# Low-rank conditioned projection, top-two MoE, conditional gated FFN, expert-choice MoE

A Trainium2 kernel in raw Bass, and a series of changes to it. Each change is traced through the code, then its result is given.

Five engine streams run side by side and are ordered only by semaphores; `link` makes the vector engine wait for its own preceding instruction. The first part projects 1,024 tokens with a low-rank conditional term, routes each to two of eight experts, and packs the assignments into blocks of 128 rows through one-hot matmuls. `run_blocks` then pipelines transpose, up, ReLU and down over `groups` of four blocks, with the bank pairs 0/1, 2/3, 4/5 and 6/7 alternating by block parity. The second part adds the weighted rows to `x`, runs a gated network whose weights are picked per batch entry, and finds a score threshold for each expert by nine counting steps. A last loop builds 256 row indices per expert, gathers those rows, applies the expert and adds its scaled result into `out` by accumulating DMA.

## The inputs

The reference program's inputs, by name, type and shape:

~~~text
x: float32 [8, 128, 128]
cond_8: float32 [8, 8]
L0_cond_W_base: float32 [128, 128]
L0_cond_b_base: float32 [128]
L0_cond_As: float32 [8, 16, 128]
L0_cond_Bs: float32 [8, 128, 16]
L0_ffn_router_w: float32 [8, 128]
L0_ffn_w1: float32 [8, 512, 128]
L0_ffn_b1: float32 [8, 512]
L0_ffn_w2: float32 [8, 128, 512]
L0_ffn_b2: float32 [8, 128]
L1_cond_W_up: float32 [8, 256, 128]
L1_cond_b_up: float32 [8, 256]
L1_cond_W_gate: float32 [8, 256, 128]
L1_cond_b_gate: float32 [8, 256]
L1_cond_W_down: float32 [8, 128, 256]
L1_cond_b_down: float32 [8, 128]
L1_ffn_Wg: float32 [128, 8]
L1_ffn_W1: float32 [8, 128, 512]
L1_ffn_b1: float32 [8, 512]
L1_ffn_W2: float32 [8, 512, 128]
L1_ffn_b2: float32 [8, 128]
~~~

## The kernel

This version passes the check below.

~~~python
from contextlib import ExitStack
import numpy as np
import concourse.bass as bass
from concourse import mybir
P = 128
T, C = 1024, 128
NC = T // P
E = 8
R = 16
F = 512
NF = F // P
H = 256
K = 2
LORA_SCALE = 32.0 / R
RING = 4
NB = K * T // P + E - 1
MIN_GROUPS = K * T // P // RING
MAX_GROUPS = -(-NB // RING)
NBP = MAX_GROUPS * RING
CAP = 256
NH = CAP // P
PAD = 4096
ROW = C + E
NJ = 8
STEPS = 9
NEG = -3.0e38
F32 = mybir.dt.float32
BF16 = mybir.dt.bfloat16
I32 = mybir.dt.int32
U32 = mybir.dt.uint32
ALU = mybir.AluOpType
ACT = mybir.ActivationFunctionType
AX = mybir.AxisListType
_WIDTHS = [("ident", P), ("tri", P), ("iota", P), ("rev", E), ("pcol", 1), ("blk0", E), ("lt", E * E),
           ("dval", K * NC), ("cval", NC), ("digits", STEPS * NJ)]
_AT, _n = {}, 0
for _name, _w in _WIDTHS:
    _AT[_name] = (_n, _n + _w)
    _n += _w
CONSTS = _n
WU, WG, WD, BU, BG, BD = 0, H, 2 * H, 3 * H, 3 * H + 2, 3 * H + 4
CW = 3 * H + 5
def constants():
    t = np.zeros((P, CONSTS), np.float32)
    p = np.arange(P)
    def put(name, v):
        a, b = _AT[name]
        t[:, a:b] = v
    put("ident", np.eye(P))
    put("tri", p[:, None] < p[None, :])
    put("iota", p[None, :])
    put("rev", E - np.arange(E)[None, :])
    put("pcol", p[:, None])
    put("blk0", P * np.arange(E)[None, :])
    e = np.arange(E)
    put("lt", (e[None, :] < e[:, None]).reshape(1, -1))
    k, c = np.meshgrid(np.arange(K), np.arange(NC), indexing="ij")
    put("dval", (P * c + T * k - PAD).reshape(1, -1))
    put("cval", P * np.arange(NC)[None, :])
    put("digits", (np.arange(NJ)[None, :] * 0.5 / NJ ** np.arange(STEPS)[:, None]).reshape(1, -1))
    return t
def adaln_moe(nc, xT, x, lora_a, lora_b, w_base, b_base, cond_rep, cond_row, router, w1, b1, w2, b2,
              cond_w, gate_w, v1, c1, v2, c2b, consts, out):
    with ExitStack() as ctx:
        def sb(name, shape, dt=F32):
            return ctx.enter_context(nc.sbuf_tensor(name, shape, dt))
        def sem(name):
            return ctx.enter_context(nc.semaphore(name))
        rows0 = nc.dram_tensor("rows0", (T, C), F32).ap()
        rows1 = nc.dram_tensor("rows1", (T, ROW), F32).ap()
        picked = nc.dram_tensor("picked", (K * T, C), F32).ap()
        bank = [ctx.enter_context(nc.psum_tensor(f"bank{i}", [P, 512], F32)) for i in range(8)]
        xT_sb = sb("xT_sb", [P, T])
        x_sb = sb("x_sb", [P, NC, C])
        a_sb = sb("a_sb", [P, E * R])
        b_sb = sb("b_sb", [P, C])
        wb_sb = sb("wb_sb", [P, C])
        bb_sb = sb("bb_sb", [P, 1])
        cr_sb = sb("cr_sb", [P, NC])
        crow = sb("crow", [1, NC, E])
        rt_sb = sb("rt_sb", [P, E])
        w1_sb = sb("w1_sb", [P, E * F])
        b1_sb = sb("b1_sb", [P, E * F])
        w2_sb = sb("w2_sb", [P, E * NF * C])
        b2_sb = sb("b2_sb", [P, E * C])
        cw_sb = sb("cw_sb", [P, NC, CW])
        gw_sb = sb("gw_sb", [P, E])
        v1_sb = sb("v1_sb", [P, E, F])
        c1_sb = sb("c1_sb", [P, E * NF])
        v2_sb = sb("v2_sb", [P, E, NF, C])
        c2b_sb = sb("c2b_sb", [P, E, C])
        cst = sb("cst", [P, CONSTS])
        b1_row = v1_sb[0:1].rearrange("p e f -> p (e f)")
        b2_row = v2_sb[0:1, 0:2].rearrange("p e f c -> p (e f c)")
        c2b_row = v2_sb[0:1, 2:4].rearrange("p e f c -> p (e f c)")
        def const(name):
            a, b = _AT[name]
            return cst[:, a:b]
        tri = sb("tri", [P, P], BF16)
        iota = sb("iota", [P, P], BF16)
        ones = sb("ones", [P, P], BF16)
        cr2 = sb("cr2", [P, NC])
        hs = sb("hs", [P, T])
        cT = sb("cT", [P, T])
        c_tok = sb("c_tok", [P, NC, C])
        lg = sb("lg", [P, NC, E])
        lg2 = sb("lg2", [P, NC, E])
        eq = sb("eq", [P, NC, E])
        top = sb("top", [P, K, NC])
        mr = sb("mr", [P, NC])
        sel = sb("sel", [P, K, NC, E])
        mask = sb("mask", [P, NC, E], BF16)
        nbig = sb("nbig", [P, E, E])
        nblk = sb("nblk", [P, E])
        before = sb("before", [P, E, E])
        cblk = sb("cblk", [P, E])
        cinc = sb("cinc", [P, E])
        base = sb("base", [P, E])
        pos = sb("pos", [P, NC, E])
        psel = sb("psel", [P, K, NC, E])
        posk = sb("posk", [P, K * NC], I32)
        blk = sb("blk", [P, K * NC], I32)
        loc = sb("loc", [P, K * NC], I32)
        slot1h = sb("slot1h", [P, K * NC, P], BF16)
        blk1h = sb("blk1h", [P, K * NC, NBP], BF16)
        blkv = sb("blkv", [P, K * NC, 2, NBP], BF16)
        idxf = sb("idxf", [P, NBP])
        sidx = sb("sidx", [P, NBP], I32)
        gidx = sb("gidx", [P, NBP], I32)
        bexp = sb("bexp", [1, NBP, E])
        bexf = sb("bexf", [1, NBP])
        bexi = sb("bexi", [1, NBP], I32)
        nall = sb("nall", [1, 1], I32)
        more = sb("more", [1, 1], I32)
        shifted = sb("shifted", [P, NC, E])
        expd = sb("expd", [P, NC, E])
        zsum = sb("zsum", [P, NC])
        dif2 = sb("dif2", [P, NC])
        wt = sb("wt", [P, K, NC])
        den = sb("den", [P, NC])
        den2 = sb("den2", [P, NC])
        xs = sb("xs", [P, RING, C])
        xsT = sb("xsT", [P, 2, P])
        hb = sb("hb", [P, 2, F])
        hT = sb("hT", [P, 2, F])
        y0 = sb("y0", [P, NBP, C])
        got = b1_sb[:, 0:K * NC * C].rearrange("p (k c d) -> p k c d", k=K, c=NC)
        xa = hs[:].rearrange("p (c d) -> p c d", c=NC)
        x1 = c_tok
        carg = sb("carg", [1, NC, E])
        cmax = sb("cmax", [1, NC])
        cexp = sb("cexp", [1, NC], I32)
        x1T = sb("x1T", [P, 2, P])
        su = sb("su", [P, 2, 2, P])
        hid = sb("hid", [P, 2, 2, P])
        dT = cT
        row = sb("row", [P, NC, ROW])
        th = sb("th", [P, NC, E])
        sc = sb("sc", [P, NC, E])
        tau = sb("tau", [P, E])
        thr = sb("thr", [P, NJ, E])
        cmp_ = sb("cmp", [P, NC, NJ * E], BF16)
        reach = sb("reach", [P, NJ, E])
        gteq = sb("gteq", [P, 2, NC * E], BF16)
        ngt = sb("ngt", [P, E])
        pe_ = sb("pe_", [P, NC, E])
        pg_ = sb("pg_", [P, NC, E])
        pos1 = sb("pos1", [P, NC, E])
        posi = sb("posi", [P, NC * E], I32)
        half = sb("half", [P, NC * E], I32)
        loc1 = sb("loc1", [P, NC * E], I32)
        one1 = slot1h[:].rearrange("p (r c) s -> p r c s", r=2)
        hlf1h = sb("hlf1h", [P, NC * E, NH], BF16)
        hlfv = sb("hlfv", [P, NC, E, 2, NH], BF16)
        idx1 = sb("idx1", [P, E * NH], I32)
        xg = sb("xg", [P, E * NH, ROW])
        xgT = sb("xgT", [P, 2, CAP])
        h1T = b1_sb[:, K * NC * C:].rearrange("p (r f s) -> p r f s", r=2, f=NF)
        yb = sb("yb", [P, 2, NH, C])
        y1 = sb("y1", [P, 2, NH, C])
        in_cond, in_const, in_w1, in_w2, in_x, in_cw = (sem(n) for n in (
            "in_cond", "in_const", "in_w1", "in_w2", "in_x", "in_cw"))
        in_gw, in_v, in_rows, spread = sem("in_gw"), sem("in_v"), sem("in_rows"), sem("spread")
        dve = sem("dve_steps")
        consts_ready = sem("consts_ready")
        cexp_ready = sem("cexp_ready")
        lora_h, lora_s, proj, cT_ready, logits = (sem(n) for n in (
            "lora_h", "lora_s", "proj", "cT_ready", "logits"))
        c_turned, c_tok_ready, rows0_written = sem("c_turned"), sem("c_tok_ready"), sem("rows0_written")
        mask_ready, prefix, onehots, slots = (sem(n) for n in ("mask_ready", "prefix", "onehots", "slots"))
        idx_ready, bexp_ready, shift_ready, exp_ready = (sem(n) for n in (
            "idx_ready", "bexp_ready", "shift_ready", "exp_ready"))
        gathered = [sem(f"gathered_{q}") for q in range(RING)]
        x_turned, xsT_ready, h_ready, hb_ready, h_turned, hT_ready, y_ready, y_kept, scattered, xa_ready = (
            sem(n) for n in ("x_turned", "xsT_ready", "h_ready", "hb_ready", "h_turned", "hT_ready",
                             "y_ready", "y_kept", "scattered", "xa_ready"))
        got_in = [sem(f"got_in_{h}") for h in range(2)]
        x1_ready, x1_turned, x1T_ready, upgate, silu_ready, hid_ready, down, dT_ready = (sem(n) for n in (
            "x1_ready", "x1_turned", "x1T_ready", "upgate", "silu_ready", "hid_ready", "down", "dT_ready"))
        d_turned, row_ready, logits1, tanh_ready, sc_ready, rows1_written, out_init = (sem(n) for n in (
            "d_turned", "row_ready", "logits1", "tanh_ready", "sc_ready", "rows1_written", "out_init"))
        cmp_ready, counted, gteq_ready, prefix1, onehot1, slots1, idx1_ready = (sem(n) for n in (
            "cmp_ready", "counted", "gteq_ready", "prefix1", "onehot1", "slots1", "idx1_ready"))
        gathered1 = [sem(f"gathered1_{e}") for e in range(E)]
        added = [sem(f"added_{e}") for e in range(E)]
        xg_turned, xgT_ready, h1_ready, h1T_ready, y1_ready, y1_kept, y1_sent = (sem(n) for n in (
            "xg_turned", "xgT_ready", "h1_ready", "h1T_ready", "y1_ready", "y1_kept", "y1_sent"))
        N_COND, N_CONST = 6, 3
        AHEAD = 3
        def run_blocks(eng, groups, stages):
            def step(k, q, first, last=0):
                for i, stage in enumerate(stages):
                    if stage and first >= i >= last:
                        stage(k - i, (q - i) % RING, first - i)
            for k in range(RING):
                step(k, k, k)
            with eng.Fori(1, groups) as g:
                for q in range(RING):
                    step(RING * g + q, q, NBP)
            for j in range(len(stages) - 1):
                step(groups * RING + j, j, NBP, last=j + 1)
        block = ctx.enter_context(nc.Block())
        @block.sync
        def _(sp):
            def load(dst, src, s):
                sp.dma_start(dst, src).then_inc(s, 16)
            load(xT_sb[:], xT, in_cond)
            load(a_sb[:], lora_a, in_cond)
            load(wb_sb[:], w_base, in_cond)
            load(b_sb[:], lora_b, in_cond)
            load(bb_sb[:], b_base, in_cond)
            load(cr_sb[:], cond_rep, in_cond)
            load(cst[:], consts, in_const)
            load(rt_sb[:], router, in_const)
            load(crow[:].rearrange("o b e -> o (b e)"), cond_row, in_const)
            load(b1_row, b1, in_rows)
            load(b2_row, b2, in_rows)
            load(c2b_row, c2b, in_rows)
            load(w1_sb[:], w1, in_w1)
            load(w2_sb[:], w2, in_w2)
            def load_cond(b):
                e = sp.value_load(cexp[0:1, b:b + 1], min_val=0, max_val=E - 1)
                load(cw_sb[:, b], cond_w[bass.ds(e, 1)].rearrange("o p w -> (o p) w"), in_cw)
            sp.wait_ge(cexp_ready, 1)
            load_cond(0)
            for g in range(2):
                sp.wait_ge(c_tok_ready, g + 1)
                load(rows0.rearrange("(c p) d -> p c d", p=P)[:, 4 * g:4 * g + 4], c_tok[:, 4 * g:4 * g + 4],
                     rows0_written)
            for b in range(1, NC):
                load_cond(b)
            load(gw_sb[:], gate_w, in_gw)
            load(c1_sb[:], c1, in_gw)
            load(x_sb[:], x.rearrange("(c p) d -> p c d", p=P), in_x)
            sp.wait_ge(spread, 3)
            for e in range(0, E):
                sp.wait_ge(x_turned, e + 2)
                load(v1_sb[:, e], v1[:, e * F:(e + 1) * F], in_v)
                load(v2_sb[:, e].rearrange("p f c -> p (f c)"), v2[:, e * NF * C:(e + 1) * NF * C], in_v)
            groups = sp.value_load(more[0:1, 0:1], min_val=0, max_val=MAX_GROUPS - MIN_GROUPS) + MIN_GROUPS
            sp.wait_ge(scattered, groups * (16 * RING))
            for h in range(2):
                for k in range(K):
                    load(got[:, k, 4 * h:4 * h + 4],
                         picked.rearrange("(k c p) d -> k p c d", p=P, k=K)[k, :, 4 * h:4 * h + 4], got_in[h])
            sp.wait_ge(x1_ready, NC)
            load(out.rearrange("(c p) d -> p c d", p=P), x1[:], out_init)
            sp.wait_ge(row_ready, NC)
            sp.wait_ge(sc_ready, 1)
            load(rows1.rearrange("(c p) d -> p c d", p=P), row[:], rows1_written)
        @block.gpsimd
        def _(pool):
            pool.wait_ge(in_rows, 48)
            pool.partition_broadcast(b1_sb[:], b1_row).then_inc(spread, 1)
            pool.partition_broadcast(b2_sb[:], b2_row).then_inc(spread, 1)
            pool.partition_broadcast(c2b_sb[:].rearrange("p e c -> p (e c)"), c2b_row).then_inc(spread, 1)
            pool.wait_ge(idx_ready, 1)
            pool.wait_ge(rows0_written, 32)
            groups = pool.value_load(more[0:1, 0:1], min_val=0, max_val=MAX_GROUPS - MIN_GROUPS) + MIN_GROUPS
            def rows_at(idx, i):
                return bass.IndirectOffsetOnAxis(ap=idx[:, i:i + 1].bitcast(U32), axis=0)
            def gather(b):
                if b >= RING:
                    pool.wait_ge(x_turned, b - RING + 1)
                pool.indirect_dma_start(out=xs[:, b % RING], out_offset=None, in_=rows0,
                                        in_offset=rows_at(gidx, b)).then_inc(gathered[b % RING], 16)
            def scatter(b):
                pool.wait_ge(y_kept, b + 1)
                pool.indirect_dma_start(out=picked, out_offset=rows_at(sidx, b), in_=y0[:, b], in_offset=None,
                                        bounds_check=K * T - 1, oob_is_err=False).then_inc(scattered, 16)
            LAG = 6
            def move_group(g):
                for b in range(RING * g, RING * g + RING):
                    gather(b)
                    if b >= LAG:
                        scatter(b - LAG)
            def move_rest(g):
                def last():
                    for b in range(RING * g - LAG, RING * g):
                        scatter(b)
                if g == MAX_GROUPS:
                    last()
                    return
                with pool.If(groups > g):
                    move_group(g)
                    move_rest(g + 1)
                with pool.Else():
                    last()
            for g in range(MIN_GROUPS):
                move_group(g)
            move_rest(MIN_GROUPS)
            def gather1(e):
                pool.wait_ge(idx1_ready, e + 1)
                for h in range(NH):
                    i = e * NH + h
                    pool.indirect_dma_start(out=xg[:, i], out_offset=None, in_=rows1,
                                            in_offset=rows_at(idx1, i)).then_inc(gathered1[e], 16)
            def add(e):
                pool.wait_ge(y1_kept, e + 1)
                if e:
                    pool.wait_ge(added[e - 1], 16 * NH)
                for h in range(NH):
                    i = e * NH + h
                    pool.indirect_dma_start(out=out, out_offset=rows_at(idx1, i), in_=y1[:, e % 2, h],
                                            in_offset=None, compute_op=ALU.add).then_inc(added[e], 16)
            pool.wait_ge(rows1_written, 16)
            for e in range(AHEAD + 2):
                gather1(e)
            pool.wait_ge(out_init, 16)
            for e in range(E):
                add(e)
                if e + AHEAD + 2 < E:
                    gather1(e + AHEAD + 2)
            pool.wait_ge(added[E - 1], 16 * NH)
        @block.tensor
        def _(pe):
            ident = const("ident")
            pe.wait_ge(in_cond, 16 * N_COND)
            for g in range(2):
                pe.matmul(bank[g][:], a_sb[:], xT_sb[:, 512 * g:512 * g + 512], start=True, stop=True).then_inc(lora_h, 1)
            for g in range(2):
                pe.matmul(bank[2 + g][:], wb_sb[:], xT_sb[:, 512 * g:512 * g + 512], start=True, stop=False)
            for g in range(2):
                pe.wait_ge(lora_s, g + 1)
                pe.matmul(bank[2 + g][:], b_sb[:], hs[:, 512 * g:512 * g + 512], start=False, stop=True).then_inc(proj, 1)
            pe.wait_ge(in_const, 16 * N_CONST)
            for c in range(NC):
                if c % 4 == 0:
                    pe.wait_ge(cT_ready, c // 4 + 1)
                mm = pe.matmul(bank[4][:, E * c:E * c + E], cT[:, P * c:P * c + P], rt_sb[:], start=True, stop=True)
            mm.then_inc(logits, 1)
            for c in range(NC):
                mm = pe.transpose(bank[5 + c // 4][:, P * (c % 4):P * (c % 4) + P], cT[:, P * c:P * c + P], ident)
                if c % 4 == 3:
                    mm.then_inc(c_turned, 1)
            def running_counts(out_ap, m, width):
                pe.matmul(out_ap[:, 0:width], tri[:], m[:, 0:width], start=True, stop=True)
                for d in range(1, NC):
                    pe.matmul(out_ap[:, d * width:NC * width], ones[:], m[:, 0:(NC - d) * width],
                              start=(d == 1), stop=False)
                pe.matmul(out_ap[:, width:NC * width], tri[:], m[:, width:NC * width], start=False, stop=True)
            def totals(out_ap, m, width):
                for c in range(NC):
                    mm = pe.matmul(out_ap, ones[:], m[:, c * width:(c + 1) * width], start=(c == 0), stop=(c == NC - 1))
                return mm
            pe.wait_ge(mask_ready, 1)
            m0 = mask[:].rearrange("p c e -> p (c e)")
            running_counts(bank[7][:, 0:NC * E], m0, E)
            totals(bank[0][:, 0:E], m0, E).then_inc(prefix, 1)
            for i in range(K * NC):
                if i % NC == 0:
                    pe.wait_ge(onehots, i // NC + 1)
                mm = pe.matmul(bank[1][:, 0:2 * NBP], slot1h[:, i], blkv[:, i].rearrange("p v b -> p (v b)"),
                               start=(i == 0), stop=(i == K * NC - 1))
            mm.then_inc(slots, 1)
            pe.wait_ge(bexp_ready, 1)
            groups = pe.value_load(more[0:1, 0:1], min_val=0, max_val=MAX_GROUPS - MIN_GROUPS) + MIN_GROUPS
            pe.wait_ge(in_w1, 16)
            pe.wait_ge(in_w2, 16)
            def turn_x(k, q, n):
                pe.wait_ge(gathered[q], (k - q) * (16 // RING) + 16)
                if n >= 2:
                    pe.wait_ge(xsT_ready, k - 1)
                pe.transpose(bank[q % 2][:, 0:P], xs[:, q], ident).then_inc(x_turned, 1)
            def up(k, q, n):
                e = pe.value_load(bexi[0:1, bass.ds(k, 1)], min_val=0, max_val=E - 1)
                pe.wait_ge(xsT_ready, k + 1)
                if n >= 2:
                    pe.wait_ge(hb_ready, k - 1)
                pe.matmul(bank[2 + q % 2][:], xsT[:, q % 2], w1_sb[:, bass.ds(e * F, F)], start=True,
                          stop=True).then_inc(h_ready, 1)
            def turn_h(k, q, n):
                pe.wait_ge(hb_ready, k + 1)
                if n >= 2:
                    pe.wait_ge(hT_ready, k - 1)
                for f in range(NF):
                    mm = pe.transpose(bank[4 + q % 2][:, P * f:P * f + P], hb[:, q % 2, P * f:P * f + P], ident)
                mm.then_inc(h_turned, 1)
            def down0(k, q, n):
                e = pe.value_load(bexi[0:1, bass.ds(k, 1)], min_val=0, max_val=E - 1)
                pe.wait_ge(hT_ready, k + 1)
                if n >= 2:
                    pe.wait_ge(y_kept, k - 1)
                for f in range(NF):
                    mm = pe.matmul(bank[6 + q % 2][:, 0:C], hT[:, q % 2, P * f:P * f + P],
                                   w2_sb[:, bass.ds(e * (NF * C) + f * C, C)], start=(f == 0), stop=(f == NF - 1))
                mm.then_inc(y_ready, 1)
            run_blocks(pe, groups, [turn_x, up, turn_h, down0])
            pe.wait_ge(in_cw, 16 * NC)
            def turn_x1(b):
                pe.wait_ge(x1_ready, b + 1)
                if b >= 2:
                    pe.wait_ge(x1T_ready, b - 1)
                pe.transpose(bank[b % 2][:, 0:P], x1[:, b], ident).then_inc(x1_turned, 1)
            def up_gate(b):
                pe.wait_ge(x1T_ready, b + 1)
                if b >= 2:
                    pe.wait_ge(hid_ready, b - 1)
                for m in range(4):
                    mm = pe.matmul(bank[2 + b % 2][:, P * m:P * m + P], cw_sb[:, b, P * m:P * m + P], x1T[:, b % 2],
                                   start=True, stop=True)
                mm.then_inc(upgate, 1)
            def down1(b):
                pe.wait_ge(hid_ready, b + 1)
                if b >= 2:
                    pe.wait_ge(dT_ready, b - 1)
                for h in range(2):
                    mm = pe.matmul(bank[4 + b % 2][:, 0:P], cw_sb[:, b, WD + P * h:WD + P * h + P],
                                   hid[:, b % 2, h], start=(h == 0), stop=(h == 1))
                mm.then_inc(down, 1)
            def turn_d(b):
                pe.wait_ge(dT_ready, b + 1)
                if b >= 1:
                    pe.wait_ge(row_ready, b)
                pe.transpose(bank[6][:, 0:P], dT[:, P * b:P * b + P], ident).then_inc(d_turned, 1)
                mm = pe.matmul(bank[7][:, E * b:E * b + E], dT[:, P * b:P * b + P], gw_sb[:], start=True, stop=True)
                return mm
            pe.wait_ge(in_gw, 32)
            for b in range(NC + 3):
                if b < NC:
                    turn_x1(b)
                if 0 <= b - 1 < NC:
                    up_gate(b - 1)
                if 0 <= b - 2 < NC:
                    down1(b - 2)
                if 0 <= b - 3 < NC:
                    mm = turn_d(b - 3)
            mm.then_inc(logits1, 1)
            for s in range(STEPS):
                pe.wait_ge(cmp_ready, s + 1)
                for c in range(NC):
                    mm = pe.matmul(bank[0][:, 0:E * NJ], ones[:], cmp_[:, c], start=(c == 0), stop=(c == NC - 1))
                mm.then_inc(counted, 1)
            pe.wait_ge(gteq_ready, 1)
            running_counts(bank[2][:, 0:NC * E], gteq[:, 0], E)
            running_counts(bank[3][:, 0:NC * E], gteq[:, 1], E)
            totals(bank[4][:, 0:E], gteq[:, 0], E).then_inc(prefix1, 1)
            def find_slots(e):
                pe.wait_ge(onehot1, e + 1)
                if e:
                    pe.wait_ge(idx1_ready, e)
                for c in range(NC):
                    mm = pe.matmul(bank[1][:, 0:2 * NH], one1[:, e % 2, c],
                                   hlfv[:, c, e].rearrange("p v h -> p (v h)"), start=(c == 0), stop=(c == NC - 1))
                mm.then_inc(slots1, 1)
            def turn_xg(e):
                pe.wait_ge(gathered1[e], 16 * NH)
                if e >= 1:
                    pe.wait_ge(xgT_ready, e)
                for h in range(NH):
                    mm = pe.transpose(bank[0][:, P * h:P * h + P], xg[:, e * NH + h, 0:C], ident)
                mm.then_inc(xg_turned, 1)
            def up1(e):
                pe.wait_ge(xgT_ready, e + 1)
                for f in range(NF):
                    g = 2 * (e % 2) + f // 2
                    if f % 2 == 0 and e >= 2:
                        pe.wait_ge(h1T_ready, 4 * (e - 2) + 2 * (f // 2) + 2)
                    mm = pe.matmul(bank[2 + g][:, CAP * (f % 2):CAP * (f % 2) + CAP], v1_sb[:, e, P * f:P * f + P],
                                   xgT[:, e % 2], start=True, stop=True)
                    if f % 2 == 1:
                        mm.then_inc(h1_ready, 1)
            def down_e(e):
                pe.wait_ge(h1T_ready, 4 * (e + 1))
                if e >= 2:
                    pe.wait_ge(y1_ready, e - 1)
                for h in range(NH):
                    for f in range(NF):
                        mm = pe.matmul(bank[6 + e % 2][:, C * h:C * h + C], h1T[:, e % 2, f, P * h:P * h + P],
                                       v2_sb[:, e, f], start=(f == 0), stop=(f == NF - 1))
                mm.then_inc(y1_sent, 1)
            pe.wait_ge(in_v, 16 * 2 * E)
            for e in range(AHEAD):
                find_slots(e)
            turn_xg(0)
            for e in range(E + 1):
                if e < E:
                    up1(e)
                if e + AHEAD < E:
                    find_slots(e + AHEAD)
                if e + 1 < E:
                    turn_xg(e + 1)
                if e >= 1:
                    down_e(e - 1)
        @block.scalar
        def _(act):
            for g in range(2):
                act.wait_ge(proj, g + 1)
                act.activation(cT[:, 512 * g:512 * g + 512], bank[2 + g][:], ACT.Identity, bias=bb_sb[:]).then_inc(cT_ready, 1)
            for g in range(2):
                act.wait_ge(c_turned, g + 1)
                act.activation(c_tok[:, 4 * g:4 * g + 4].rearrange("p c d -> p (c d)"), bank[5 + g][:], ACT.Copy).then_inc(c_tok_ready, 1)
            act.wait_ge(shift_ready, 1)
            act.activation(expd[:], shifted[:], ACT.Exp).then_inc(exp_ready, 1)
            act.activation(den[:], dif2[:], ACT.Exp).then_inc(exp_ready, 1)
            def take_x(k, q, n):
                act.wait_ge(x_turned, k + 1)
                if n >= 2:
                    act.wait_ge(h_ready, k - 1)
                act.activation(xsT[:, q % 2], bank[q % 2][:, 0:P], ACT.Copy).then_inc(xsT_ready, 1)
            def take_h(k, q, n):
                act.wait_ge(h_turned, k + 1)
                if n >= 2:
                    act.wait_ge(y_ready, k - 1)
                act.activation(hT[:, q % 2], bank[4 + q % 2][:], ACT.Relu).then_inc(hT_ready, 1)
            act.wait_ge(bexp_ready, 1)
            groups = act.value_load(more[0:1, 0:1], min_val=0, max_val=MAX_GROUPS - MIN_GROUPS) + MIN_GROUPS
            run_blocks(act, groups, [take_x, None, take_h])
            def take_x1(b):
                act.wait_ge(x1_turned, b + 1)
                if b >= 2:
                    act.wait_ge(upgate, b - 1)
                act.activation(x1T[:, b % 2], bank[b % 2][:, 0:P], ACT.Copy).then_inc(x1T_ready, 1)
            def silu(b):
                act.wait_ge(upgate, b + 1)
                if b >= 2:
                    act.wait_ge(hid_ready, b - 1)
                for h in range(2):
                    ins = act.activation(su[:, b % 2, h], bank[2 + b % 2][:, P * h:P * h + P], ACT.Silu,
                                         bias=cw_sb[:, b, BU + h:BU + h + 1])
                ins.then_inc(silu_ready, 1)
            def take_d(b):
                act.wait_ge(down, b + 1)
                act.activation(dT[:, P * b:P * b + P], bank[4 + b % 2][:, 0:P], ACT.Identity,
                               bias=cw_sb[:, b, BD:BD + 1]).then_inc(dT_ready, 1)
            def take_row(b):
                act.wait_ge(d_turned, b + 1)
                act.activation(row[:, b, 0:C], bank[6][:, 0:P], ACT.Copy).then_inc(row_ready, 1)
            for b in range(NC + 3):
                if b < NC:
                    take_x1(b)
                if 0 <= b - 1 < NC:
                    silu(b - 1)
                if 0 <= b - 2 < NC:
                    take_d(b - 2)
                if 0 <= b - 3 < NC:
                    take_row(b - 3)
            act.wait_ge(logits1, 1)
            act.activation(th[:].rearrange("p c e -> p (c e)"), bank[7][:, 0:NC * E], ACT.Tanh, scale=0.5).then_inc(tanh_ready, 1)
            def take_xg(e):
                act.wait_ge(xg_turned, e + 1)
                if e >= 2:
                    act.wait_ge(h1_ready, 2 * (e - 1))
                act.activation(xgT[:, e % 2], bank[0][:, 0:CAP], ACT.Copy).then_inc(xgT_ready, 1)
            def gelu(e):
                if e >= 2:
                    act.wait_ge(y1_sent, e - 1)
                for f in range(NF):
                    if f % 2 == 0:
                        act.wait_ge(h1_ready, 2 * e + f // 2 + 1)
                    act.activation(h1T[:, e % 2, f], bank[2 + 2 * (e % 2) + f // 2][:, CAP * (f % 2):CAP * (f % 2) + CAP],
                                   ACT.Gelu, bias=c1_sb[:, e * NF + f:e * NF + f + 1]).then_inc(h1T_ready, 1)
            take_xg(0)
            for e in range(E):
                gelu(e)
                if e + 1 < E:
                    take_xg(e + 1)
        @block.vector
        def _(v):
            done = [0]
            def link(ins):
                done[0] = done[0] + 1
                ins.then_inc(dve, 1)
                v.wait_ge(dve, done[0])
            def bc(ap, dim, n):
                return ap.unsqueeze(dim).to_broadcast([*ap.shape[:dim], n, *ap.shape[dim:]])
            def int_sum(out_ap, in_ap):
                with nc.allow_low_precision(reason="integers, exact in float32"):
                    return v.tensor_reduce(out_ap, in_ap, AX.X, ALU.add)
            link(v.memset(ones[:], 1.0))
            v.wait_ge(in_cond, 16 * N_COND)
            link(v.tensor_scalar(cr2[:], cr_sb[:], LORA_SCALE, None, ALU.mult))
            for g in range(2):
                v.wait_ge(lora_h, g + 1)
                v.tensor_tensor(hs[:, 512 * g:512 * g + 512].rearrange("p (c t) -> p c t", t=P),
                                bank[g][:].rearrange("p (c t) -> p c t", t=P),
                                bc(cr2[:, 4 * g:4 * g + 4], 2, P), ALU.mult).then_inc(lora_s, 1)
            v.wait_ge(in_const, 16 * N_CONST)
            v.tensor_copy(tri[:], const("tri"))
            link(v.tensor_copy(iota[:], const("iota")))
            link(v.tensor_reduce(cmax[:], crow[:], AX.X, ALU.max))
            link(v.tensor_tensor(carg[:], crow[:], bc(cmax[:], 2, E), ALU.is_equal))
            link(v.tensor_tensor(carg[:], carg[:], bc(const("rev")[0:1], 1, NC), ALU.mult))
            link(v.tensor_reduce(cmax[:], carg[:], AX.X, ALU.max))
            v.tensor_scalar(cexp[:], cmax[:], -1.0, float(E), ALU.mult, ALU.add).then_inc(cexp_ready, 1)
            v.wait_ge(logits, 1)
            link(v.tensor_copy(lg[:].rearrange("p c e -> p (c e)"), bank[4][:, 0:NC * E]))
            for k in range(K):
                src = (lg, lg2)[k]
                link(v.tensor_reduce(top[:, k], src[:], AX.X, ALU.max))
                link(v.tensor_tensor(eq[:], src[:], bc(top[:, k], 2, E), ALU.is_equal))
                link(v.tensor_tensor(eq[:], eq[:], bc(const("rev"), 1, NC), ALU.mult))
                link(v.tensor_reduce(mr[:], eq[:], AX.X, ALU.max))
                link(v.tensor_tensor(sel[:, k], eq[:], bc(mr[:], 2, E), ALU.is_equal))
                if k == 0:
                    link(v.scalar_tensor_tensor(lg2[:], sel[:, 0], NEG, lg[:], ALU.mult, ALU.add))
            v.tensor_tensor(mask[:], sel[:, 0], sel[:, 1], ALU.add).then_inc(mask_ready, 1)
            v.tensor_tensor(dif2[:], top[:, 1], top[:, 0], ALU.subtract)
            v.tensor_tensor(shifted[:], lg[:], bc(top[:, 0], 2, E), ALU.subtract).then_inc(shift_ready, 1)
            v.wait_ge(prefix, 1)
            link(v.tensor_tensor(nbig[:], bc(bank[0][:, 0:E], 2, E), bc(const("blk0"), 1, E), ALU.is_gt))
            link(v.tensor_reduce(nblk[:], nbig[:], AX.X, ALU.add))
            link(v.tensor_tensor(before[:], bc(nblk[:], 1, E), const("lt").rearrange("p (a b) -> p a b", b=E), ALU.mult))
            link(v.tensor_reduce(cblk[:], before[:], AX.X, ALU.add))
            v.tensor_scalar(base[:], cblk[:], float(P), None, ALU.mult)
            link(v.tensor_tensor(cinc[:], cblk[:], nblk[:], ALU.add))
            link(v.tensor_tensor(pos[:], bank[7][:, 0:NC * E].rearrange("p (c e) -> p c e", e=E), bc(base[:], 1, NC), ALU.add))
            for k in range(K):
                ins = v.tensor_tensor(psel[:, k], sel[:, k], pos[:], ALU.mult)
            link(ins)
            link(int_sum(posk[:], psel[:].rearrange("p k c e -> p (k c) e")))
            v.tensor_scalar(blk[:], posk[:], 7, None, ALU.logical_shift_right)
            link(v.tensor_scalar(loc[:], posk[:], P - 1, None, ALU.bitwise_and))
            link(v.tensor_tensor(blk1h[:], bc(iota[:, 0:NBP], 1, K * NC), bc(blk[:], 2, NBP), ALU.is_equal))
            v.tensor_scalar(blkv[:, :, 0], blk1h[:], const("pcol"), None, ALU.mult)
            v.tensor_tensor(blkv[:, :, 1], blk1h[:], bc(const("dval"), 2, NBP), ALU.mult)
            for i in range(K * NC):
                ins = v.tensor_scalar(slot1h[:, i], iota[:], loc[:, i:i + 1], None, ALU.is_equal)
                if i % NC == NC - 1:
                    ins.then_inc(onehots, 1)
            link(v.tensor_tensor(bexp[:], bc(cinc[0:1], 1, NBP), bc(iota[0:1, 0:NBP], 2, E), ALU.is_le))
            link(v.tensor_reduce(bexf[:], bexp[:], AX.X, ALU.add))
            link(v.tensor_scalar(nall[:], cinc[0:1, E - 1:E], float(RING - 1 - RING * MIN_GROUPS), None, ALU.add))
            link(v.tensor_scalar(more[:], nall[:], 2, None, ALU.logical_shift_right))
            v.tensor_scalar(bexi[:], bexf[:], float(E - 1), None, ALU.min).then_inc(bexp_ready, 1)
            v.wait_ge(slots, 1)
            link(v.tensor_reduce(idxf[:], bank[1][:, 0:2 * NBP].rearrange("p (v b) -> p b v", v=2), AX.X, ALU.add))
            link(v.tensor_scalar(sidx[:], idxf[:], float(PAD), None, ALU.add))
            v.tensor_scalar(gidx[:], sidx[:], T - 1, None, ALU.bitwise_and).then_inc(idx_ready, 1)
            v.wait_ge(spread, 3)
            def add_b1(k, q, n):
                e = v.value_load(bexi[0:1, bass.ds(k, 1)], min_val=0, max_val=E - 1)
                v.wait_ge(h_ready, k + 1)
                if n >= 2:
                    v.wait_ge(h_turned, k - 1)
                v.tensor_tensor(hb[:, q % 2], bank[2 + q % 2][:], b1_sb[:, bass.ds(e * F, F)], ALU.add).then_inc(hb_ready, 1)
            def add_b2(k, q, n):
                e = v.value_load(bexi[0:1, bass.ds(k, 1)], min_val=0, max_val=E - 1)
                v.wait_ge(y_ready, k + 1)
                v.tensor_tensor(y0[:, bass.ds(k, 1)].rearrange("p o c -> p (o c)"), bank[6 + q % 2][:, 0:C],
                                b2_sb[:, bass.ds(e * C, C)], ALU.add).then_inc(y_kept, 1)
            v.wait_ge(bexp_ready, 1)
            groups = v.value_load(more[0:1, 0:1], min_val=0, max_val=MAX_GROUPS - MIN_GROUPS) + MIN_GROUPS
            run_blocks(v, groups, [None, add_b1, None, add_b2])
            v.wait_ge(exp_ready, 2)
            link(v.tensor_reduce(zsum[:], expd[:], AX.X, ALU.add))
            link(v.scalar_tensor_tensor(den2[:], zsum[:], 1e-9, den[:], ALU.mult, ALU.add))
            link(v.tensor_scalar(den2[:], den2[:], 1.0, None, ALU.add))
            link(v.reciprocal(wt[:, 0], den2[:]))
            link(v.tensor_tensor(wt[:, 1], wt[:, 0], den[:], ALU.mult))
            v.wait_ge(in_x, 16)
            def add_first(c):
                v.wait_ge(got_in[c // 4], 32)
                v.scalar_tensor_tensor(xa[:, c], got[:, 0, c], wt[:, 0, c:c + 1], x_sb[:, c], ALU.mult, ALU.add).then_inc(xa_ready, 1)
            add_first(0)
            for c in range(NC):
                if c + 1 < NC:
                    add_first(c + 1)
                v.wait_ge(xa_ready, c + 1)
                v.scalar_tensor_tensor(x1[:, c], got[:, 1, c], wt[:, 1, c:c + 1], xa[:, c], ALU.mult, ALU.add).then_inc(x1_ready, 1)
            v.wait_ge(in_cw, 16 * NC)
            for b in range(NC):
                v.wait_ge(silu_ready, b + 1)
                if b >= 2:
                    v.wait_ge(down, b - 1)
                for h in range(2):
                    ins = v.scalar_tensor_tensor(hid[:, b % 2, h], bank[2 + b % 2][:, P * (2 + h):P * (3 + h)],
                                                 cw_sb[:, b, BG + h:BG + h + 1], su[:, b % 2, h], ALU.add, ALU.mult)
                ins.then_inc(hid_ready, 1)
            v.wait_ge(tanh_ready, 1)
            link(v.tensor_scalar(sc[:], th[:], 1.0, 0.5, ALU.add, ALU.mult))
            v.tensor_copy(row[:, :, C:ROW], sc[:]).then_inc(sc_ready, 1)
            link(v.memset(tau[:], 0.0))
            for s in range(STEPS):
                digit = const("digits")[:, NJ * s:NJ * s + NJ]
                link(v.tensor_tensor(thr[:], bc(tau[:], 1, NJ), bc(digit, 2, E), ALU.add))
                v.tensor_tensor(cmp_[:].rearrange("p c (j e) -> p c j e", j=NJ), bc(sc[:], 2, NJ),
                                bc(thr[:], 1, NC), ALU.is_ge).then_inc(cmp_ready, 1)
                v.wait_ge(counted, s + 1)
                link(v.scalar_tensor_tensor(reach[:], bank[0][:, 0:E * NJ].rearrange("p (j e) -> p j e", j=NJ), float(CAP),
                                            thr[:], ALU.is_ge, ALU.mult))
                link(v.tensor_reduce(tau[:], reach[:].rearrange("p j e -> p e j"), AX.X, ALU.max))
            gt = gteq[:, 0].rearrange("p (c e) -> p c e", e=E)
            at = gteq[:, 1].rearrange("p (c e) -> p c e", e=E)
            v.tensor_tensor(gt, sc[:], bc(tau[:], 1, NC), ALU.is_gt)
            ins = v.tensor_tensor(at, sc[:], bc(tau[:], 1, NC), ALU.is_equal)
            ins.then_inc(gteq_ready, 1)
            v.wait_ge(prefix1, 1)
            v.tensor_copy(ngt[:], bank[4][:, 0:E])
            link(v.tensor_tensor(pg_[:], bank[2][:, 0:NC * E].rearrange("p (c e) -> p c e", e=E), gt, ALU.mult))
            link(v.tensor_tensor(pe_[:], bank[3][:, 0:NC * E].rearrange("p (c e) -> p c e", e=E), bc(ngt[:], 1, NC), ALU.add))
            link(v.tensor_tensor(pe_[:], pe_[:], at, ALU.mult))
            link(v.tensor_tensor(pos1[:], pg_[:], pe_[:], ALU.add))
            link(v.tensor_tensor(pg_[:], gt, at, ALU.add))
            link(v.tensor_scalar(pg_[:], pg_[:], -float(T), float(T), ALU.mult, ALU.add))
            link(v.tensor_tensor(posi[:].rearrange("p (c e) -> p c e", e=E), pos1[:], pg_[:], ALU.add))
            v.tensor_scalar(half[:], posi[:], 7, None, ALU.logical_shift_right)
            link(v.tensor_scalar(loc1[:], posi[:], P - 1, None, ALU.bitwise_and))
            link(v.tensor_tensor(hlf1h[:], bc(iota[:, 0:NH], 1, NC * E), bc(half[:], 2, NH), ALU.is_equal))
            v.tensor_scalar(hlfv[:, :, :, 0].rearrange("p c e h -> p (c e) h"), hlf1h[:], const("pcol"), None, ALU.mult)
            v.tensor_tensor(hlfv[:, :, :, 1].rearrange("p c e h -> p c e h"), hlf1h[:].rearrange("p (c e) h -> p c e h", e=E),
                            bc(bc(const("cval"), 2, E), 3, NH), ALU.mult)
            def place(e):
                if e >= 2:
                    v.wait_ge(slots1, e - 1)
                for c in range(NC):
                    ins = v.tensor_scalar(one1[:, e % 2, c], iota[:], loc1[:, c * E + e:c * E + e + 1], None, ALU.is_equal)
                ins.then_inc(onehot1, 1)
            def index(e):
                v.wait_ge(slots1, e + 1)
                int_sum(idx1[:, NH * e:NH * e + NH],
                        bank[1][:, 0:2 * NH].rearrange("p (v h) -> p h v", v=2)).then_inc(idx1_ready, 1)
            def score(e):
                v.wait_ge(y1_sent, e + 1)
                if e >= 2:
                    v.wait_ge(added[e - 2], 16 * NH)
                v.tensor_tensor(yb[:, e % 2], bank[6 + e % 2][:, 0:NH * C].rearrange("p (h c) -> p h c", c=C),
                                bc(c2b_sb[:, e], 1, NH), ALU.add).then_inc(y1_ready, 1)
                v.wait_ge(y1_ready, e + 1)
                for h in range(NH):
                    ins = v.tensor_scalar(y1[:, e % 2, h], yb[:, e % 2, h], xg[:, e * NH + h, C + e:C + e + 1], None, ALU.mult)
                ins.then_inc(y1_kept, 1)
            place(0)
            for e in range(E + AHEAD + 1):
                if e + 1 < E:
                    place(e + 1)
                if e < E:
                    index(e)
                if 0 <= e - AHEAD - 1 < E:
                    score(e - AHEAD - 1)
def kernel(x, cond_8, L0_cond_W_base, L0_cond_b_base, L0_cond_As, L0_cond_Bs, L0_ffn_router_w, L0_ffn_w1,
           L0_ffn_b1, L0_ffn_w2, L0_ffn_b2, L1_cond_W_up, L1_cond_b_up, L1_cond_W_gate, L1_cond_b_gate,
           L1_cond_W_down, L1_cond_b_down, L1_ffn_Wg, L1_ffn_W1, L1_ffn_b1, L1_ffn_W2, L1_ffn_b2):
    import concourse.bacc as _bacc
    from concourse.bass_utils import run_bass_kernel_spmd as _run
    a = np.asarray
    table = constants()
    xf = a(x).reshape(T, C)
    parts = (P, E, F // P, C)
    cond_w = np.concatenate([
        a(L1_cond_W_up).transpose(0, 2, 1), a(L1_cond_W_gate).transpose(0, 2, 1),
        a(L1_cond_W_down).transpose(0, 2, 1).reshape(E, 2, P, C).transpose(0, 2, 1, 3).reshape(E, P, 2 * C),
        a(L1_cond_b_up).reshape(E, 2, P).transpose(0, 2, 1), a(L1_cond_b_gate).reshape(E, 2, P).transpose(0, 2, 1),
        a(L1_cond_b_down).reshape(E, P, 1)], axis=2)
    laid_out = {
        "xT": xf.T,
        "x": xf,
        "lora_a": a(L0_cond_As).reshape(E * R, C).T,
        "lora_b": a(L0_cond_Bs).transpose(0, 2, 1).reshape(E * R, C),
        "w_base": a(L0_cond_W_base).T,
        "b_base": a(L0_cond_b_base).reshape(C, 1),
        "cond_rep": np.repeat(a(cond_8).T, R, axis=0),
        "cond_row": a(cond_8).reshape(1, NC * E),
        "router": a(L0_ffn_router_w).T,
        "w1": a(L0_ffn_w1).transpose(2, 0, 1).reshape(C, E * F),
        "b1": a(L0_ffn_b1).reshape(1, E * F),
        "w2": a(L0_ffn_w2).transpose(2, 0, 1).reshape(NF, P, E, C).transpose(1, 2, 0, 3).reshape(P, E * NF * C),
        "b2": a(L0_ffn_b2).reshape(1, E * C),
        "cond_w": cond_w,
        "gate_w": a(L1_ffn_Wg),
        "v1": a(L1_ffn_W1).transpose(1, 0, 2).reshape(C, E * F),
        "c1": a(L1_ffn_b1).reshape(E, NF, P).transpose(2, 0, 1).reshape(P, E * NF),
        "v2": a(L1_ffn_W2).reshape(E, NF, P, C).transpose(2, 0, 1, 3).reshape(P, E * NF * C),
        "c2b": a(L1_ffn_b2).reshape(1, E * C),
        "consts": table,
    }
    nc = _bacc.Bacc("TRN2", target_bir_lowering=False, num_devices=1)
    arrays, args = {}, []
    for name, v in laid_out.items():
        v = np.ascontiguousarray(v)
        arrays[f"in_{name}"] = v
        args.append(nc.dram_tensor(f"in_{name}", v.shape, mybir.dt.from_np(v.dtype), kind="ExternalInput").ap())
    args.append(nc.dram_tensor("out_x", (T, C), F32, kind="ExternalOutput").ap())
    adaln_moe(nc, *args)
    r = _run(nc, [arrays], core_ids=[0])
    return r.results[0]["out_x"].reshape(NC, P, C)
~~~

## The check

Each version is built for the chip and then run in the instruction-level simulator with its race detector on. The run must end, and the outputs must be finite and agree with the reference within bounds. A version can fail by a data race (a PSUM bank conflict among them), a semaphore race, a deadlock, NaN or inf, wrong values, a read of memory that it has not written, or a refusal by the build. The simulator fills memory that was never written with NaN and refuses most reads of bytes that still belong to an earlier tile.

## Change 1, to the kernel above

~~~diff
--- before.py
+++ after.py
@@ -136,6 +136,7 @@
         expd = sb("expd", [P, NC, E])
         zsum = sb("zsum", [P, NC])
         dif2 = sb("dif2", [P, NC])
+        scrap = sb("scrap", [P, 1])
         wt = sb("wt", [P, K, NC])
         den = sb("den", [P, NC])
         den2 = sb("den2", [P, NC])
@@ -209,15 +210,15 @@
         AHEAD = 3
         def run_blocks(eng, groups, stages):
             def step(k, q, first, last=0):
-                for i, stage in enumerate(stages):
-                    if stage and first >= i >= last:
-                        stage(k - i, (q - i) % RING, first - i)
+                for i, work in stages:
+                    if first >= i >= last:
+                        work(k - i, (q - i) % RING, first - i)
             for k in range(RING):
                 step(k, k, k)
             with eng.Fori(1, groups) as g:
                 for q in range(RING):
                     step(RING * g + q, q, NBP)
-            for j in range(len(stages) - 1):
+            for j in range(max(i for i, _ in stages)):
                 step(groups * RING + j, j, NBP, last=j + 1)
         block = ctx.enter_context(nc.Block())
         @block.sync
@@ -335,6 +336,11 @@
         @block.tensor
         def _(pe):
             ident = const("ident")
+            def keep_warm(out_bank, n):
+                for _ in range(n):
+                    pe.matmul(out_bank[:], ones[:], ones[:].unsqueeze(1).to_broadcast([P, 4, P]), start=True, stop=True)
+            pe.wait_ge(consts_ready, 1)
+            keep_warm(bank[7], 8)
             pe.wait_ge(in_cond, 16 * N_COND)
             for g in range(2):
                 pe.matmul(bank[g][:], a_sb[:], xT_sb[:, 512 * g:512 * g + 512], start=True, stop=True).then_inc(lora_h, 1)
@@ -373,6 +379,7 @@
                 mm = pe.matmul(bank[1][:, 0:2 * NBP], slot1h[:, i], blkv[:, i].rearrange("p v b -> p (v b)"),
                                start=(i == 0), stop=(i == K * NC - 1))
             mm.then_inc(slots, 1)
+            keep_warm(bank[0], 14)
             pe.wait_ge(bexp_ready, 1)
             groups = pe.value_load(more[0:1, 0:1], min_val=0, max_val=MAX_GROUPS - MIN_GROUPS) + MIN_GROUPS
             pe.wait_ge(in_w1, 16)
@@ -405,7 +412,9 @@
                     mm = pe.matmul(bank[6 + q % 2][:, 0:C], hT[:, q % 2, P * f:P * f + P],
                                    w2_sb[:, bass.ds(e * (NF * C) + f * C, C)], start=(f == 0), stop=(f == NF - 1))
                 mm.then_inc(y_ready, 1)
-            run_blocks(pe, groups, [turn_x, up, turn_h, down0])
+            run_blocks(pe, groups, [(1, up), (0, turn_x), (2, turn_h), (3, down0)])
+            pe.wait_ge(scattered, groups * (16 * RING))
+            keep_warm(bank[0], 14)
             pe.wait_ge(in_cw, 16 * NC)
             def turn_x1(b):
                 pe.wait_ge(x1_ready, b + 1)
@@ -492,6 +501,7 @@
             pe.wait_ge(in_v, 16 * 2 * E)
             for e in range(AHEAD):
                 find_slots(e)
+            keep_warm(bank[7], 10)
             turn_xg(0)
             for e in range(E + 1):
                 if e < E:
@@ -513,6 +523,7 @@
             act.wait_ge(shift_ready, 1)
             act.activation(expd[:], shifted[:], ACT.Exp).then_inc(exp_ready, 1)
             act.activation(den[:], dif2[:], ACT.Exp).then_inc(exp_ready, 1)
+            act.activation(scrap[:], bb_sb[:], ACT.Silu)
             def take_x(k, q, n):
                 act.wait_ge(x_turned, k + 1)
                 if n >= 2:
@@ -525,7 +536,7 @@
                 act.activation(hT[:, q % 2], bank[4 + q % 2][:], ACT.Relu).then_inc(hT_ready, 1)
             act.wait_ge(bexp_ready, 1)
             groups = act.value_load(more[0:1, 0:1], min_val=0, max_val=MAX_GROUPS - MIN_GROUPS) + MIN_GROUPS
-            run_blocks(act, groups, [take_x, None, take_h])
+            run_blocks(act, groups, [(0, take_x), (2, take_h)])
             def take_x1(b):
                 act.wait_ge(x1_turned, b + 1)
                 if b >= 2:
@@ -557,6 +568,7 @@
                     take_row(b - 3)
             act.wait_ge(logits1, 1)
             act.activation(th[:].rearrange("p c e -> p (c e)"), bank[7][:, 0:NC * E], ACT.Tanh, scale=0.5).then_inc(tanh_ready, 1)
+            act.activation(scrap[:], bb_sb[:], ACT.Gelu)
             def take_xg(e):
                 act.wait_ge(xg_turned, e + 1)
                 if e >= 2:
@@ -587,7 +599,7 @@
             def int_sum(out_ap, in_ap):
                 with nc.allow_low_precision(reason="integers, exact in float32"):
                     return v.tensor_reduce(out_ap, in_ap, AX.X, ALU.add)
-            link(v.memset(ones[:], 1.0))
+            v.memset(ones[:], 1.0).then_inc(consts_ready, 1)
             v.wait_ge(in_cond, 16 * N_COND)
             link(v.tensor_scalar(cr2[:], cr_sb[:], LORA_SCALE, None, ALU.mult))
             for g in range(2):
@@ -661,7 +673,7 @@
                                 b2_sb[:, bass.ds(e * C, C)], ALU.add).then_inc(y_kept, 1)
             v.wait_ge(bexp_ready, 1)
             groups = v.value_load(more[0:1, 0:1], min_val=0, max_val=MAX_GROUPS - MIN_GROUPS) + MIN_GROUPS
-            run_blocks(v, groups, [None, add_b1, None, add_b2])
+            run_blocks(v, groups, [(1, add_b1), (3, add_b2)])
             v.wait_ge(exp_ready, 2)
             link(v.tensor_reduce(zsum[:], expd[:], AX.X, ALU.add))
             link(v.scalar_tensor_tensor(den2[:], zsum[:], 1e-9, den[:], ALU.mult, ALU.add))
@@ -740,11 +752,9 @@
                 for h in range(NH):
                     ins = v.tensor_scalar(y1[:, e % 2, h], yb[:, e % 2, h], xg[:, e * NH + h, C + e:C + e + 1], None, ALU.mult)
                 ins.then_inc(y1_kept, 1)
-            place(0)
             for e in range(E + AHEAD + 1):
-                if e + 1 < E:
-                    place(e + 1)
                 if e < E:
+                    place(e)
                     index(e)
                 if 0 <= e - AHEAD - 1 < E:
                     score(e - AHEAD - 1)
~~~

The change adds `keep_warm` matmuls and two `scrap` activations, passes `run_blocks` numbered stages with `up` ahead of `turn_x`, and calls `place(e)` directly before `index(e)`. Two things are to be checked: whether every bank given to `keep_warm` holds nothing still to be read when it is overwritten, and whether the new orders of stages and of `place` leave every semaphore wait reachable.

`consts_ready` is raised by the `memset` of `ones`, the vector engine's first instruction, and `keep_warm(bank[7], 8)` follows the wait on it; `running_counts` fills `bank[7]` only later. `keep_warm(bank[0], 14)` after `slots` stands behind `onehots` 2, raised after `link` has waited out the `nbig` read of `bank[0]`. The next follows `up`, which waited for `xsT_ready` of every block, and `scattered` at 64 per group, four scatters of 16. The last, on `bank[7]`, follows `cmp_ready`, itself behind `tanh_ready`. Nothing unread is overwritten.

In step k, `up(k-1)` needs `xsT_ready` k. `take_x(k-1)` raises it from `turn_x(k-1)`, issued a step earlier, so `turn_x(k)` may stand behind `up`. The drain loop still makes three steps for tensor and vector, two for scalar.

`find_slots(e)` needs `onehot1` e+1 and `idx1_ready` e, from `place(e)` and `index(e-1)`; both precede `index(e)`, which waits for it. `score(0)` now precedes `place(5)`, and `down_e(0)` precedes `find_slots(5)`. Every wait is reached.

Verdict: it passes the check.

Result: the version passed the check.

## Change 2, on top of change 1

~~~diff
--- before.py
+++ after.py
@@ -523,7 +523,6 @@
             act.wait_ge(shift_ready, 1)
             act.activation(expd[:], shifted[:], ACT.Exp).then_inc(exp_ready, 1)
             act.activation(den[:], dif2[:], ACT.Exp).then_inc(exp_ready, 1)
-            act.activation(scrap[:], bb_sb[:], ACT.Silu)
             def take_x(k, q, n):
                 act.wait_ge(x_turned, k + 1)
                 if n >= 2:
~~~

The `Silu` activation that writes `scrap` from `bb_sb` after the two `Exp` activations is removed from the scalar engine's stream. Two things are to be checked: whether no instruction reads `scrap` or waits on a count that the removed activation supplied, and whether `silu` still gets its inputs and its function without that earlier call.

The removed line wrote the single column of `scrap` and carried no `.then_inc`. Elsewhere `scrap` appears in its declaration and as the output of `act.activation(scrap[:], bb_sb[:], ACT.Gelu)`; no instruction takes it as an input. The two `Exp` activations carry the two increments for `v.wait_ge(exp_ready, 2)`, and the following `act.wait_ge(bexp_ready, 1)` is fed by the vector engine. No reader and no count is lost.

`silu(b)` reads `bank[2 + b % 2]` and the `BU` columns of `cw_sb`. It waits for `upgate` b+1, raised by the last of the four matmuls of `up_gate(b)`. Those are issued after `pe.wait_ge(in_cw, 16 * NC)`, 128 for eight loads, so the bias has landed too.

The function comes from `ACT.Silu` in that same call. The Trainium skill, page "ScalarE: Activation LUTs", states that the compiler back end puts a table load before every activation that needs one. The removed call supplied no value and no function that `silu` lacks, so its results are unchanged.

Verdict: it passes the check.

Result: the version passed the check.

## Change 3, to the kernel above

~~~diff
--- before.py
+++ after.py
@@ -146,14 +146,14 @@
         y0 = sb("y0", [P, NBP, C])
         got = b1_sb[:, 0:K * NC * C].rearrange("p (k c d) -> p k c d", k=K, c=NC)
         xa = hs[:].rearrange("p (c d) -> p c d", c=NC)
-        x1 = c_tok
+        x1 = sb("x1", [P, NC, C])
         carg = sb("carg", [1, NC, E])
         cmax = sb("cmax", [1, NC])
         cexp = sb("cexp", [1, NC], I32)
         x1T = sb("x1T", [P, 2, P])
         su = sb("su", [P, 2, 2, P])
         hid = sb("hid", [P, 2, 2, P])
-        dT = cT
+        dT = sb("dT", [P, T])
         row = sb("row", [P, NC, ROW])
         th = sb("th", [P, NC, E])
         sc = sb("sc", [P, NC, E])
~~~

`x1` and `dT`, which were aliases of `c_tok` and `cT`, become SBUF tensors of their own. Two things are to be checked: whether each element of the new `x1` and `dT` is written, and signalled by `x1_ready` or `dT_ready`, before it is read, and whether the two added tensors fit in the SBUF partition beside all the others.

Each `x1[:, c]` is written by the `scalar_tensor_tensor` that ends in `.then_inc(x1_ready, 1)`, eight in all; `turn_x1(b)` waits for b+1 and the load into `out` waits for `NC`. `take_d(b)` writes 128 columns of `dT` and raises `dT_ready`; `turn_d(b)` waits for b+1. Every element is written and signalled before it is read.

The Trainium skill, page "SBUF — State Buffer", gives 224 KiB per partition less 16 KiB of descriptor scratch, so at most 212,992 bytes. Allocations are padded to 32 bytes per partition, and a one-row tensor takes its bytes on all partitions. In declaration order, `xT_sb` to `cst` take 127,360 bytes, `tri` to `c_tok` 13,088, `lg` to `den2` 11,520, `xs` to `y0` 23,552, `x1` to `row` 17,984 and `th` to `yb` 17,536.

The new `x1` and `dT` are 4,096 bytes each in that list. The sum is 211,040, which leaves at most 1,952 bytes. `y1`, `[P, 2, NH, C]` in float32, comes next and needs 2 * 2 * 128 * 4 = 2,048. It cannot be placed, so the build stops there.

Verdict: the build refuses it.

Result: the version was refused by the build.

~~~text
AssertionError: ran out of SBUF while allocating tensor y1 (dt.float32[128, 2, 2, 128]); need 2048B, have 1792B (base=227552, top=229344)
  line 794, in kernel: adaln_moe(nc, *args)
  line 180, in adaln_moe: y1 = sb("y1", [P, 2, NH, C])
  line 66, in sb: return ctx.enter_context(nc.sbuf_tensor(name, shape, dt))
~~~

## Change 4, on top of change 1

~~~diff
--- before.py
+++ after.py
@@ -379,7 +379,6 @@
                 mm = pe.matmul(bank[1][:, 0:2 * NBP], slot1h[:, i], blkv[:, i].rearrange("p v b -> p (v b)"),
                                start=(i == 0), stop=(i == K * NC - 1))
             mm.then_inc(slots, 1)
-            keep_warm(bank[0], 14)
             pe.wait_ge(bexp_ready, 1)
             groups = pe.value_load(more[0:1, 0:1], min_val=0, max_val=MAX_GROUPS - MIN_GROUPS) + MIN_GROUPS
             pe.wait_ge(in_w1, 16)
~~~

The call `keep_warm(bank[0], 14)` between the `slots` increment and the wait on `bexp_ready` is removed from the tensor block. Two things are to be checked: whether the first `turn_x` write to `bank[0]` is still ordered after the vector engine's read of the totals there, and whether nothing depends on data or a semaphore count from the removed matmuls.

`totals(bank[0][:, 0:E], m0, E)` writes the totals, and the vector instruction that writes `nbig` reads them. It is wrapped in `link`, which waits for that instruction's own `dve` increment, so each later vector increment comes after the read has finished. At least two of these reach `turn_x(0)`, the next write to `bank[0]`. The tensor engine has passed `onehots` 2 in the slot matmuls. `turn_x(0)` also waits for `gathered[0]` at 16, and that gather is issued only after `idx_ready`. The write is ordered after the read.

The fourteen removed matmuls put products of `ones` into all 512 columns of `bank[0]` and carried no `.then_inc`. The next reader of the bank is `take_x(0)`, which takes columns 0 to 127 after `x_turned` 1, when `turn_x(0)` has transposed into exactly those columns.

`mm.then_inc(slots, 1)` belongs to the last slot matmul, issued before the removed call. `bexp_ready` is raised with `bexi` on the vector engine, whose last wait on the tensor engine before it is `prefix`. No data and no count came from the removed matmuls.

Verdict: it passes the check.

Result: the version passed the check.
